# A change to a kernel

A Trainium2 kernel in raw Bass. Each change is traced through the code before it is run; then its result is given, and at the end why.

## The inputs

The reference program's inputs, by name, type and shape:

~~~text
x: float32 [6250, 128]
src: int32 [200000]
dst: int32 [200000]
edge_weight: float32 [200000]
L0_gnn_weight: float32 [3, 128, 128]
L0_gnn_w_ih: float32 [384, 128]
L0_gnn_w_hh: float32 [384, 128]
L0_gnn_b_ih: float32 [384]
L0_gnn_b_hh: float32 [384]
L1_gnn_W0: float32 [128, 128]
L1_gnn_b0: float32 [128]
L1_gnn_W1: float32 [128, 128]
L1_gnn_b1: float32 [128]
L1_gnn_W2: float32 [128, 128]
L1_gnn_b2: float32 [128]
~~~

## The kernel

This version passes the check below. Parts that the changes do not touch are left out, as marked.

~~~python
from contextlib import ExitStack
import concourse.bass as bass
from concourse import mybir
# ... lines 4 to 9 stand in the diff
N_NODES = 6250
N_EDGES = 200000
N_LAYERS = 3
# ... lines 13 to 20 left out
TILES = -(-N_NODES // P)
NODES = TILES * P
# ... lines 23 to 25 left out
GW = NODES // GROUPS
# ... lines 27 to 29 left out
SLABS = 7
SH = TILES // SLABS
ROW = TILES * SUB
# ... lines 33 to 42 stand in the diff
STRIPS_PER_GATHER = WIN * LANES // SUB
BATCHES_PER_GATHER = STRIPS_PER_GATHER * STRIP_BATCHES
EB = 125
BLOCKS = N_EDGES // EB
# ... lines 47 to 53 stand in the diff
        def sb(name, shape, dt=F32):
            return ctx.enter_context(nc.sbuf_tensor(name, shape, dt))
        def sem(name):
            return ctx.enter_context(nc.semaphore(name))
        adj_w = nc.dram_tensor("adj_w", [SIZE + P], F32).ap()
        adj_c = nc.dram_tensor("adj_c", [SIZE + P], F32).ap()
        adj_h = nc.dram_tensor("adj_h", [SIZE], F16).ap()
        def strip_rows(adj):
            return adj[0:SIZE].rearrange("(u p e) -> u p e", p=P, e=ROW)
# ... lines 63 to 69 stand in the diff
            return shared[:, NODES + i * GW:NODES + (i + 1) * GW]
        Y = sb("Y", [P, TILES, P])
        ring = sb("ring", [P, SLABS, PARTS, SH, SUB])
        ident = sb("ident", [P, P])
# ... lines 74 to 88 left out
        x_tops = sb("x_tops", [P, GROUPS])
        x_top = sb("x_top", [P, 1])
        bound = sb("bound", [P, 1])
# ... lines 92 to 108 stand in the diff
        dst_r = sb("dst_r", [EB, EB], I32)
        w_r = sb("w_r", [EB, EB])
        same = sb("same", [EB, EB])
        both = sb("both", [EB, EB])
        junk = sb("junk", [EB, EB])
        earlier = sb("earlier", [EB, EB])
        thresholds = sb("thresholds", [EB, STRIPS - 1])
        tjunk = sb("tjunk", [EB, STRIPS - 1])
        row_id = sb("row_id", [EB, 1])
        w_sum = sb("w_sum", [EB, 1])
        count = sb("count", [EB, 1])
        n_before = sb("n_before", [EB, 1])
        lo_i = sb("lo_i", [EB, 1], I32)
# ... lines 122 to 125 left out
        ps = ctx.enter_context(nc.psum_tensor("ps", [P, 8, 512], F32))
        s_const = sem("s_const")
# ... lines 128 to 137 left out
        s_setp = sem("s_setp")
# ... lines 139 to 161 left out
        s_yh = sem("s_yh")
        s_mark = sem("s_mark")
        s_tops = sem("s_tops")
# ... lines 165 to 174 stand in the diff
        s_colv = sem("s_colv")
        s_hot = sem("s_hot")
        s_hotw = sem("s_hotw")
        s_bmm = sem("s_bmm")
        s_bev = sem("s_bev")
# ... lines 180 to 182 left out
        s_mark_dve = sem("s_mark_dve")
        s_mark_pool = sem("s_mark_pool")
        s_mark_pe = sem("s_mark_pe")
# ... lines 186 to 198 stand in the diff
        SET0 = 1
        SET_ALL = SET0 + NC + 3 + 1
        ring_flat = ring[:, :, :, :, :].rearrange("p s u h c -> p (s u h c)")
        def prep(i, dt=F32, width=GATHERS * SLOTS):
            v = ring_flat[0:LANES, i * GATHERS * SLOTS:i * GATHERS * SLOTS + width]
            return v if dt == F32 else v.bitcast(dt)
        def by_window(v, width=SLOTS):
            return v.rearrange("p (g e) -> p g e", e=width)
        strip_w = ring_flat[:, 0:2 * ROW].rearrange("p (b h c) -> p b h c", b=2, h=TILES)
# ... lines 208 to 215 stand in the diff
        Y_low = y_flat[:, NODES // 2:NODES].bitcast(F16).rearrange("p (t f) -> p t f", f=P)
        out_buf = ring_flat[:, 0:NODES].rearrange("p (t f) -> p t f", f=P)
        def group(t, g):
            return t[:, bass.ds(g * GW, GW)]
        def tile_cols(t, n=1):
            return slice(t * P, (t + n) * P)
# ... lines 222 to 227 stand in the diff
            sp.dma_start(w_raw[:, 0:3, :], w_ih.rearrange("(c p) f -> p c f", p=P)).then_inc(s_in, 16)
            sp.dma_start(w_raw[:, 3:6, :], w_hh.rearrange("(c p) f -> p c f", p=P)).then_inc(s_in, 16)
# ... lines 230 to 241 stand in the diff
                with sp.Fori(0, GATHERS) as t:
                    for b in range(STRIPS_PER_GATHER):
                        u = STRIPS_PER_GATHER * t + b
                        sp.wait_ge(s_bev, 2 * BUFS + 2 * STRIP_BATCHES * (u + 1))
                        for adj, strip in ((adj_w, strip_w), (adj_h, strip_h)):
                            sp.dma_start(strip_rows(adj)[bass.ds(u, 1), :, :].rearrange("o p e -> (o p) e"),
                                         strip[:, b, :, :].rearrange("p h c -> p (h c)"))\
                              .then_inc(s_strip[b], 16)
                        sp.wait_ge(s_strip[b], 32 * (t + 1))
                        sp.sem_inc(s_sfree, 1)
            with sp.Else():
                sp.wait_ge(s_zfill, 1)
# ... lines 254 to 257 left out
                with sp.Fori(0, BLOCKS) as b:
                    edges = bass.ds(b * EB, EB)
                    sp.wait_ge(s_bv, START + BV * b)
                    cols = [(src_c, src), (dst_c, dst)]
                    for k, (t, a) in enumerate(cols):
                        sp.dma_start(t[:, :], a[edges].rearrange("(p o) -> p o", o=1)).then_inc(s_ld[k], 16)
# ... lines 264 to 266 left out
                sp.wait_ge(s_scattered, START + BLOCKS)
            sp.sem_inc(s_built, 1)
            def stream(adj, dest, first):
                with sp.Fori(0, N_LAYERS) as l:
                    with sp.Fori(0, GROUPS) as g:
                        n = (first + l) * GROUPS + g
                        for s in range(SLABS):
                            sp.wait_ge(s_used, SLABS * n + s + 1)
# ... lines 275 to 282 left out
            for j, (c, n) in enumerate(CHUNKS):
                sp.wait_ge(s_outa, j + 1)
# ... lines 285 to 287 left out
                else:
                    sp.dma_start(out[FULL * P:N_NODES, :], out_buf[0:TAIL, FULL, :]).then_inc(s_out, 16)
            sp.wait_ge(s_out, 16 * NC)
        @block.gpsimd
        def _(pool):
            pool.memset(ident[:, :], 0.0).then_inc(s_const, 1)
            pool.memset(earlier[:, :], 1.0).then_inc(s_const, 1)
            pool.wait_ge(s_const, 2)
            pool.affine_select(out=ident[:, :], in_=ident[:, :], compare_op=ALU.not_equal, fill=1.0,
                               base=0, pattern=[[-1, P]], channel_multiplier=1).then_inc(s_const, 1)
            pool.affine_select(out=earlier[:, :], in_=earlier[:, :], compare_op=ALU.is_gt, fill=0.0,
                               base=0, pattern=[[-1, EB]], channel_multiplier=1).then_inc(s_const, 1)
            pool.iota(thresholds[:, :], pattern=[[SUB, STRIPS - 1]], base=SUB, channel_multiplier=0,
                      allow_small_or_imprecise_dtypes=True).then_inc(s_const, 1)
            pool.iota(row_id[:, :], pattern=[[0, 1]], base=0, channel_multiplier=1,
                      allow_small_or_imprecise_dtypes=True).then_inc(s_const, 1)
            pool.memset(eps_t[:, :], EPS).then_inc(s_const, 1)
            pool.memset(averager[:, :], 1.0 / P).then_inc(s_const, 1)
            pool.memset(x_tops[:, :], NORM_BOUND).then_inc(s_const, 1)
            pool.iota(bases[:, :], pattern=[[WIN * LANES, GATHERS]], base=0, channel_multiplier=WIN,
# ... lines 308 to 341 stand in the diff
                    pool.wait_ge(s_bv, START + BV * (b + 1))
                    pool.sem_inc(s_mark_pool, 1)
                    for adj, val, s in ((adj_w, w_sum, s_scw), (adj_c, count, s_scc)):
                        pool.indirect_dma_start(out=adj.rearrange("(e o) -> e o", o=1),
                                                out_offset=bass.IndirectOffsetOnAxis(ap=cell[:, 0:1], axis=0),
                                                in_=val[:, :], in_offset=None, compute_op=ALU.add).then_inc(s, 16)
                    pool.wait_ge(s_scw, 16 * (b + 1))
                    pool.wait_ge(s_scc, 16 * (b + 1))
                    pool.sem_inc(s_scattered, 1)
        @block.tensor
        def _(pe):
            pe.sem_inc(s_used, SLABS)
            pe.sem_inc(s_evac, FREE)
            pe.sem_inc(s_gate, FREE)
            for s in (s_gv, s_rz, s_n, s_ye, s_bv, s_scattered):
                pe.sem_inc(s, START)
            pe.sem_inc(s_bmm, BUFS)
            pe.sem_inc(s_bev, 2 * BUFS)
            pe.sem_inc(s_sfree, AHEAD)
            pe.sem_inc(s_cent, AHEAD)
            pe.sem_inc(s_std, AHEAD)
            pe.wait_ge(s_const, N_CONST)
            pe.wait_ge(s_in, 16 * N_IN)
            for j, (c, n) in enumerate(CHUNKS):
                if j >= 2:
                    pe.wait_ge(s_setv, SET0 + j - 1)
                for k in range(n):
                    mm = pe.transpose(ps[:, 6 + j % 2, k * P:(k + 1) * P], Y[:, c + k, :], ident[:, :])
                mm.then_inc(s_setp, 1)
            for j in range(9):
                mm = pe.transpose(ps[:, j // 4, (j % 4) * P:(j % 4 + 1) * P], w_raw[:, j, :], ident[:, :])
            mm.then_inc(s_setp, 1)
            pe.wait_ge(s_setv, SET_ALL)
            def node_major(layer, w):
                for j, (c, n) in enumerate(CHUNKS):
                    pe.wait_ge(s_ye, START + NC * layer + max(j - 1, 0))
                    for k in range(n):
                        mm = pe.matmul(ps[:, 6 + j % 2, k * P:(k + 1) * P], xT[:, tile_cols(c + k)], w,
                                       start=True, stop=True)
                    mm.then_inc(s_yp, 1)
                pe.wait_ge(s_ye, START + NC * layer + NC)
                pe.sem_inc(s_mark_pe, 1)
            def aggregate(n, bank, last=True):
                pe.wait_ge(s_evac, n + 1)
                for s in range(SLABS):
                    pe.wait_ge(s_slab[s], 16 * (n + 1))
                    for k in range(SH):
                        h = s * SH + k
                        mm = pe.matmul(ps[:, bank, 0:GW], Y[:, h, :], ring[:, s, :, k, :],
                                       start=(h == 0), stop=(last and h == TILES - 1))
                    mm.then_inc(s_used, 1)
            def gates(n, par, g):
                xg = xT[:, bass.ds(g * GW, GW)]
                pe.wait_ge(s_evac, FREE + n + 1)
                pe.wait_ge(s_rz, START + 2 * n)
                pe.wait_ge(s_gv, START + GV * n)
                for bank, c in ((2, 0), (3, 1)):
                    pe.matmul(ps[:, bank, 0:GW], wT[:, c, :], aggS[par], start=True, stop=False)
# ... lines 400 to 433 stand in the diff
                n0 = l * GROUPS
                pe.wait_ge(s_gv, START + GV * n0)
                node_major(l, gw[:, bass.ds(l, 1), :].rearrange("p o f -> p (o f)"))
# ... lines 437 to 465 left out
            with pe.If(fits):
                with pe.Fori(0, N_LAYERS) as l:
# ... lines 468 to 473 left out
                    pe.transpose(ps[:, 3, 0:P], w_row[:, :], ident[:, :]).then_inc(s_bnd, 1)
                    pe.wait_ge(s_sc, SC * l + 9)
                    for j, (c, n) in enumerate(CHUNKS):
                        pe.wait_ge(s_ye, START + NC * layer + max(j - 3, 0))
                        for k in range(n):
                            mm = pe.matmul(ps[:, 4 + j % 4, k * P:(k + 1) * P], xT[:, tile_cols(c + k)], wcur[:, :],
                                           start=True, stop=True)
                        mm.then_inc(s_yp, 1)
                    pe.wait_ge(s_ye, START + NC * layer + NC)
                    pe.sem_inc(s_mark_pe, 1)
                    with pe.Fori(0, GROUPS // 2) as i:
                        for par in range(2):
                            n = n0 + 2 * i + par
                            pe.wait_ge(s_evac, n + 1)
                            for s in range(SLABS):
                                pe.wait_ge(s_slab[s], 16 * (n + 1))
                                for k in range(SH):
                                    for part in (Y_high, Y_low):
                                        mm = pe.matmul(ps[:, par, 0:GW], part[:, s * SH + k, :], ring_h[:, s, :, k, :],
                                                       start=(s == 0 and k == 0 and part is Y_high), stop=False)
                                mm.then_inc(s_used, 1)
# ... lines 495 to 510 left out
            for j, (c, n) in enumerate(CHUNKS):
# ... lines 512 to 514 left out
                for k in range(n):
                    mm = pe.transpose(ps[:, 4 + j % 4, k * P:(k + 1) * P], xT[:, tile_cols(c + k)], ident[:, :])
                mm.then_inc(s_outp, 1)
        @block.scalar
        def _(act):
# ... lines 520 to 523 left out
            for k, b in enumerate((b0, b1, b2)):
                act.dma_start(bg[:, k:k + 1], b.rearrange("(p o) -> p o", o=1)).then_inc(s_in, 16)
            def evac(n, par):
                act.wait_ge(s_used, SLABS * (n + 2))
                act.wait_ge(s_gate, n + 1)
                act.activation(aggS[par], ps[:, par, 0:GW], ACT.Copy).then_inc(s_evac, 1)
# ... lines 530 to 534 left out
                act.wait_ge(s_gv, START + GV * n + 2)
                act.activation(n_t, t_t, ACT.Tanh).then_inc(s_n, 1)
# ... lines 537 to 557 stand in the diff
                evac(n0, 0)
                with act.Fori(0, GROUPS // 2 - 1) as i:
# ... lines 560 to 567 left out
            def layer_norm(which):
                with act.Fori(0, GROUPS) as g:
                    act.wait_ge(s_cent, AHEAD + which * GROUPS + g + 1)
                    act.activation(group(y_flat, g), group(xT, g), ACT.Square).then_inc(s_sq, 1)
# ... lines 572 to 578 left out
            with act.Fori(0, GROUPS) as g:
                act.wait_ge(s_norm, g + 1)
                act.activation(group(resT, g), group(xT, g), ACT.Copy).then_inc(s_res, 1)
            with act.If(fits):
                with act.Fori(0, N_LAYERS) as l:
                    for j, (c, n) in enumerate(CHUNKS):
                        act.wait_ge(s_yp, NC * (N_LAYERS + l) + j + 1)
# ... lines 586 to 604 left out
            for j, (c, n) in enumerate(CHUNKS):
                act.wait_ge(s_outp, j + 1)
                act.activation(out_buf[:, c:c + n, :],
                               ps[:, 4 + j % 4, 0:n * P].rearrange("p (t f) -> p t f", f=P), ACT.Copy)\
                   .then_inc(s_outa, 1)
        @block.vector
        def _(dve):
            dve.memset(Y[:, FULL, :], 0.0).then_inc(s_setv, 1)
            for j, (c, n) in enumerate(CHUNKS):
                dve.wait_ge(s_setp, j + 1)
                dve.tensor_copy(xT[:, tile_cols(c, n)], ps[:, 6 + j % 2, 0:n * P]).then_inc(s_setv, 1)
            dve.wait_ge(s_setp, NC + 1)
            for j in range(3):
                n = min(4, 9 - 4 * j)
                dve.tensor_copy(wT[:, 4 * j:4 * j + n, :], ps[:, j, 0:n * P].rearrange("p (c f) -> p c f", f=P))\
                   .then_inc(s_setv, 1)
# ... lines 621 to 688 stand in the diff
                    for s in s_ld:
                        dve.wait_ge(s, 16 * (b + 1))
                    dve.wait_ge(s_scattered, START + b)
                    done = [0]
                    def step(ins):
                        done[0] += 1
                        ins.then_inc(s_bv, 1)
                        if done[0] < BV:
                            dve.wait_ge(s_bv, START + BV * b + done[0])
                    strip, major, minor, col, rep, keep, m1, m2 = (scal[:, i:i + 1] for i in range(8))
                    step(dve.tensor_scalar(same[:, :], src_r[:, :], src_c[:, 0:1], None, ALU.is_equal))
                    step(dve.scalar_tensor_tensor(out=both[:, :], in0=dst_r[:, :], scalar=dst_c[:, 0:1], in1=same[:, :],
                                                  op0=ALU.is_equal, op1=ALU.mult))
# ... lines 702 to 707 left out
                    step(dve.tensor_scalar(tjunk[:, :], thresholds[:, :], m1, 0.0, ALU.is_le, ALU.add,
                                           accum_out=strip))
# ... lines 710 to 723 left out
                    dve.sem_inc(s_mark_dve, 1)
# ... lines 725 to 729 left out
            def take_node_major(layer):
                for j, (c, n) in enumerate(CHUNKS):
                    dve.wait_ge(s_yp, NC * layer + j + 1)
                    dve.tensor_copy(Y[:, c:c + n, :], ps[:, 6 + j % 2, 0:n * P].rearrange("p (c f) -> p c f", f=P))\
                       .then_inc(s_ye, 1)
            with dve.Fori(0, N_LAYERS) as l:
                take_node_major(l)
                with dve.Fori(0, GROUPS) as g:
# ... lines 738 to 742 left out
                    dve.scalar_tensor_tensor(out=t_t, in0=ps[:, 5, 0:GW], scalar=bhh[:, 2:3], in1=r_t,
                                             op0=ALU.add, op1=ALU.mult).then_inc(s_gv, 1)
                    dve.wait_ge(s_gv, START + GV * n + 1)
                    dve.scalar_tensor_tensor(out=t_t, in0=ps[:, 4, 0:GW], scalar=bih[:, 2:3], in1=t_t,
                                             op0=ALU.add, op1=ALU.add).then_inc(s_gv, 1)
                    dve.wait_ge(s_n, START + n + 1)
                    dve.tensor_tensor(xg, xg, n_t, ALU.subtract).then_inc(s_gv, 1)
# ... lines 750 to 753 left out
                    dve.tensor_tensor(xg, xg, n_t, ALU.add).then_inc(s_gv, 1)
            def layer_norm(which):
                with dve.Fori(0, GROUPS) as g:
                    dve.tensor_tensor(group(xT, g), group(xT, g), group(resT, g), ALU.add).then_inc(s_sum, 1)
# ... lines 758 to 763 left out
                with dve.Fori(0, GROUPS) as g:
                    n = which * GROUPS + g
                    dve.wait_ge(s_std, AHEAD + n + 1)
                    dve.reciprocal(group(y_flat, g), group(y_flat, g)).then_inc(s_rec, 1)
                    dve.wait_ge(s_rec, n + 1)
                    dve.tensor_tensor(group(xT, g), group(xT, g), group(y_flat, g), ALU.mult).then_inc(s_norm, 1)
            dve.wait_ge(s_gv, START + GV * N_LAYERS * GROUPS)
            layer_norm(0)
            with dve.If(fits):
                with dve.Fori(0, N_LAYERS) as l:
# ... lines 774 to 776 left out
                    def sc_step(ins, wait=True):
                        scaled[0] += 1
                        ins.then_inc(s_sc, 1)
                        if wait:
                            dve.wait_ge(s_sc, SC * l + scaled[0])
                    def one(t):
# ... lines 783 to 794 left out
                    sc_step(dve.tensor_copy(bcur[:, :], bg[:, bass.ds(l, 1)]), wait=False)
                    assert scaled[0] == SC
                    for j, (c, n) in enumerate(CHUNKS):
                        dve.wait_ge(s_yh, NC * l + j + 1)
                        dve.tensor_tensor(Y_low[:, c:c + n, :],
                                          ps[:, 4 + j % 4, 0:n * P].rearrange("p (t f) -> p t f", f=P),
                                          Y_high[:, c:c + n, :], ALU.subtract).then_inc(s_ye, 1)
                    with dve.Fori(0, GROUPS) as g:
                        dve.wait_ge(s_evac, FREE + layer * GROUPS + g + 1)
                        dve.sem_inc(s_mark, 1)
                        dve.tensor_reduce(x_tops[:, bass.ds(g, 1)], group(xT, g), mybir.AxisListType.X, ALU.max)\
                           .then_inc(s_tops, 1)
                    dve.wait_ge(s_tops, (l + 1) * GROUPS)
            with dve.Else():
                with dve.Fori(0, N_LAYERS) as l:
                    dve.wait_ge(s_evac, FREE + (N_LAYERS + l) * GROUPS)
                    dve.tensor_copy(wcur[:, :], wT[:, bass.ds(6 + l, 1), :].rearrange("p o f -> p (o f)")).then_inc(s_cur, 1)
                    dve.tensor_copy(bcur[:, :], bg[:, bass.ds(l, 1)]).then_inc(s_cur, 1)
                    take_node_major(N_LAYERS + l)
# ... lines 814 to 820 stand in the diff
    import concourse.bacc as _bacc
# ... lines 822 to 827 stand in the diff
        arrays[f"in_{name}"] = a
        args.append(nc.dram_tensor(f"in_{name}", a.shape, _mybir.dt.from_np(a.dtype), kind="ExternalInput").ap())
    args.append(nc.dram_tensor("out_0", (N_NODES, P), _mybir.dt.float32, kind="ExternalOutput").ap())
    gnn_program(nc, *args)
    r = _run(nc, [arrays], core_ids=[0])
    return r.results[0]["out_0"]
~~~

## The check

Each version is built for the chip and then run in the instruction-level simulator with its race detector on. The run must end, and the outputs must be finite and agree with the reference within bounds. A version can fail by a data race, a semaphore race, a deadlock, NaN or inf, wrong values, a read of memory that it has not written, or a refusal by the build. The simulator fills memory that was never written with NaN and refuses most reads of bytes that still belong to an earlier tile.

## Change 1, to the kernel above

~~~diff
--- before.py
+++ after.py
@@ -4,6 +4,7 @@
 F32 = mybir.dt.float32
 I32 = mybir.dt.int32
 F16 = mybir.dt.float16
+BF16 = mybir.dt.bfloat16
 ALU = mybir.AluOpType
 ACT = mybir.ActivationFunctionType
 P = 128
@@ -33,10 +34,13 @@
 SIZE = STRIPS * P * ROW
 WIN = 2
 SLOTS = P
+SHARE = SLOTS // WIN
 LANES = 112
 GATHERS = NODES // WIN // LANES
 WINDOWS = GATHERS * LANES
-KEYS = WIN * TILES
+FOREIGN = P
+PREPS = 4
+PG = GATHERS // PREPS
 BATCH = 4
 BUFS = 4
 STRIP_BATCHES = SUB // WIN // BATCH
@@ -47,7 +51,7 @@
 CHUNK = 4
 CHUNKS = [(c, min(CHUNK, TILES - c)) for c in range(0, TILES, CHUNK)]
 NC = len(CHUNKS)
-def gnn_program(nc, x, src, dst, edge_weight, gnn_w, w_ih, w_hh, b_ih, b_hh,
+def gnn_program(nc, x, src, dst, firsts, edge_weight, gnn_w, w_ih, w_hh, b_ih, b_hh,
                 W0, b0, W1, b1, W2, b2, out):
     ctx = ExitStack()
     with ctx:
@@ -63,7 +67,7 @@
         def strips(adj):
             return adj[0:SIZE].rearrange("(u p h c) -> p u h c", p=P, h=TILES, c=SUB)
         xT = sb("xT", [P, NODES])
-        shared = sb("shared", [P, 3 * WINDOWS])
+        shared = sb("shared", [P, 3 * (WINDOWS + LANES)])
         columns = shared[:, :].rearrange("p (k w) -> p k w", k=3)
         resT = shared[:, 0:NODES]
         def gate_buffer(i):
@@ -92,17 +96,27 @@
         expo = sb("expo", [P, 1], I32)
         scale = sb("scale", [P, 1], I32)
         unscale = sb("unscale", [P, 1], I32)
-        firsts = nc.dram_tensor("firsts", [BLOCKS], I32).ap()
         bases = sb("bases", [LANES, GATHERS])
         n_blocks = sb("n_blocks", [LANES, GATHERS])
         in_block = sb("in_block", [LANES, GATHERS])
         block_i = sb("block_i", [LANES, GATHERS], I32)
-        start_i = sb("start_i", [LANES, GATHERS], I32)
-        covered = sb("covered", [LANES, 1])
+        starts = sb("starts", [LANES, GATHERS])
+        starts_i = sb("starts_i", [LANES, GATHERS], I32)
+        below = sb("below", [LANES, WIN + 1, GATHERS])
+        places = sb("places", [LANES, WIN, GATHERS])
+        degrees = sb("degrees", [LANES, WIN, GATHERS])
+        take = sb("take", [LANES, WIN, GATHERS + 2])
+        take_i = sb("take_i", [LANES, WIN, GATHERS + 2], I32)
+        take_now = sb("take_now", [LANES, WIN], I32)
+        slot_lo = sb("slot_lo", [LANES, WIN, GATHERS + 1])
+        slot_hi = sb("slot_hi", [LANES, WIN, GATHERS + 1])
+        disorder = sb("disorder", [LANES, PREPS])
+        covered = sb("covered", [LANES, 2])
+        slot_iota = sb("slot_iota", [LANES, SHARE])
         ones = sb("ones", [LANES, 1])
         flag = sb("flag", [1, 1], I32)
         iota_lo = sb("iota_lo", [P, P])
-        iota_key = sb("iota_key", [P, KEYS])
+        iota_key = sb("iota_key", [P, TILES])
         src_c = sb("src_c", [EB, 1], I32)
         dst_c = sb("dst_c", [EB, 1], I32)
         src_r = sb("src_r", [EB, EB], I32)
@@ -165,10 +179,12 @@
         s_out = sem("s_out")
         s_first = sem("s_first")
         s_pv = sem("s_pv")
-        s_rows = sem("s_rows")
-        s_wdst = sem("s_wdst")
+        s_rows = [sem(f"s_rows{c}") for c in range(PREPS)]
+        s_wdst = [sem(f"s_wdst{c}") for c in range(PREPS)]
+        s_take = sem("s_take")
         s_wsrc = sem("s_wsrc")
         s_wwgt = sem("s_wwgt")
+        s_key = sem("s_key")
         s_cov = sem("s_cov")
         s_flag = sem("s_flag")
         s_colp = sem("s_colp")
@@ -186,13 +202,21 @@
         GV = 5
         BV = 19
         N_IN = 17
-        N_CONST = 13
+        N_CONST = 17
         AHEAD = 2
-        PREP_CNT = 1 + GATHERS
-        PREP_START = PREP_CNT + 2 + 4
-        PREP_COVER = PREP_START + 4
-        PREP_ALL = PREP_COVER + 4
-        COL_BANKS = 3 * GATHERS // 4
+        KEY_STEPS = 7
+        QUARTER = BATCHES_PER_GATHER // 4
+        BLOCK_STEPS, START_STEPS, DEGREE_STEPS = PG + 2, 4, 9
+        order = [("block", 0)]
+        for c in range(1, PREPS):
+            order += [("block", c), ("start", c - 1)] + ([("degree", c - 2)] if c > 1 else [])
+        order += [("start", PREPS - 1), ("degree", PREPS - 2), ("degree", PREPS - 1)]
+        BLOCKS_READY, STARTS_READY, steps = {}, {}, 1
+        for kind, c in order:
+            steps += {"block": BLOCK_STEPS, "start": START_STEPS, "degree": DEGREE_STEPS}[kind]
+            if kind != "degree":
+                (BLOCKS_READY if kind == "block" else STARTS_READY)[c] = steps
+        PREP_ALL = steps + 9
         START = 1
         FREE = 2
         SC = 9
@@ -208,8 +232,21 @@
         strip_h = ring_flat[:, 2 * ROW:3 * ROW].bitcast(F16).rearrange("p (b h c) -> p b h c", b=2, h=TILES)
         y_flat = Y[:, :, :].rearrange("p t f -> p (t f)")
         hot_lo = y_flat[:, 0:BUFS * BATCH * P].rearrange("p (b w l) -> p b w l", b=BUFS, w=BATCH)
-        hot_key = y_flat[:, BUFS * BATCH * P:BUFS * BATCH * (P + 2 * KEYS)].rearrange(
-            "p (b w k x) -> p b w k x", b=BUFS, w=BATCH, k=2)
+        after_lo = BUFS * BATCH * P
+        hot_key = y_flat[:, after_lo:after_lo + BUFS * BATCH * TILES].rearrange("p (b w x) -> p b w x", b=BUFS, w=BATCH)
+        after_key = after_lo + BUFS * BATCH * TILES
+        hot_weight = y_flat[:, after_key:after_key + BUFS * BATCH * TILES]\
+            .rearrange("p (b w x) -> p b w x", b=BUFS, w=BATCH)
+        after_weight = after_key + BUFS * BATCH * TILES
+        bits_lo, bits_key = (
+            y_flat[:, start:start + BUFS * BATCH * width].bitcast(BF16)
+            .rearrange("p (b w x h) -> p b w x h", b=BUFS, w=BATCH, h=2)[:, :, :, :, 1]
+            for start, width in ((0, P), (after_lo, TILES)))
+        def stage(i, dt=F32):
+            v = y_flat[0:LANES, after_weight + i * SLOTS:after_weight + (i + 1) * SLOTS]
+            return v if dt == F32 else v.bitcast(dt)
+        src_now, weight_now, key_now, lo_now, int_now, from_lo, to_hi = range(7)
+        COLUMN_BANK = 2 * ((2 * QUARTER + 1) % BUFS)
         ring_h = ring_flat[:, 0:SLABS * GW * SH // 2].bitcast(F16).rearrange(
             "p (s u h c) -> p s u h c", s=SLABS, u=PARTS, h=SH)
         Y_high = y_flat[:, 0:NODES // 2].bitcast(F16).rearrange("p (t f) -> p t f", f=P)
@@ -222,6 +259,8 @@
         block = ctx.enter_context(nc.Block())
         @block.sync
         def _(sp):
+            sp.dma_start(prep(4, I32, BLOCKS), firsts.rearrange("(o b) -> o b", o=1).to_broadcast([LANES, BLOCKS]))\
+              .then_inc(s_first, 16)
             sp.wait_ge(s_setv, 1)
             sp.dma_start(Y[:, 0:FULL, :], x[0:FULL * P, :].rearrange("(t p) f -> p t f", p=P)).then_inc(s_in, 16)
             sp.dma_start(Y[0:TAIL, FULL, :], x[FULL * P:N_NODES, :]).then_inc(s_in, 16)
@@ -230,12 +269,6 @@
             for k, w in enumerate((W0, W1, W2)):
                 sp.dma_start(w_raw[:, 6 + k, :], w).then_inc(s_in, 16)
             sp.dma_start(gw[:, :, :], gnn_w.rearrange("l i o -> i l o")).then_inc(s_in, 16)
-            with nc.allow_non_contiguous_dma(reason="one destination of each block"):
-                sp.dma_start(firsts.rearrange("(b o) -> b o", o=1),
-                             dst.rearrange("(b e) -> b e", e=EB)[:, 0:1]).then_inc(s_first, 16)
-            sp.wait_ge(s_first, 16)
-            sp.dma_start(prep(4, I32, BLOCKS), firsts.rearrange("(o b) -> o b", o=1).to_broadcast([LANES, BLOCKS]))\
-              .then_inc(s_first, 16)
             sp.wait_ge(s_flag, 1)
             fits = sp.value_load(flag[0:1, 0:1], min_val=0, max_val=1)
             with sp.If(fits):
@@ -308,34 +341,75 @@
                       allow_small_or_imprecise_dtypes=True).then_inc(s_const, 1)
             pool.iota(iota_lo[:, :], pattern=[[1, P]], base=0, channel_multiplier=0,
                       allow_small_or_imprecise_dtypes=True).then_inc(s_const, 1)
-            pool.iota(iota_key[:, :], pattern=[[1, KEYS]], base=0, channel_multiplier=0,
+            pool.iota(iota_key[:, :], pattern=[[1, TILES]], base=-FOREIGN, channel_multiplier=0,
+                      allow_small_or_imprecise_dtypes=True).then_inc(s_const, 1)
+            pool.iota(slot_iota[:, :], pattern=[[1, SHARE]], base=0, channel_multiplier=0,
                       allow_small_or_imprecise_dtypes=True).then_inc(s_const, 1)
             pool.memset(ones[:, :], 1.0).then_inc(s_const, 1)
-            pool.wait_ge(s_pv, PREP_CNT + 2)
+            pool.memset(take[:, :, :], 0.0).then_inc(s_const, 1)
+            pool.memset(slot_lo[:, :, :], 0.0).then_inc(s_const, 1)
+            pool.memset(slot_hi[:, :, :], 0.0).then_inc(s_const, 1)
             rows = by_window(prep(3, I32, GATHERS * EB), EB)
-            for g in range(GATHERS):
-                pool.indirect_dma_start(out=rows[:, g, :], out_offset=None, in_=dst.rearrange("(b e) -> b e", e=EB),
-                                        in_offset=bass.IndirectOffsetOnAxis(ap=block_i[:, g:g + 1], axis=0))\
-                    .then_inc(s_rows, 16)
-            pool.wait_ge(s_pv, PREP_START)
-            for i, arr, dt, s in ((1, dst, I32, s_wdst), (0, src, I32, s_wsrc), (2, edge_weight, F32, s_wwgt)):
-                for g in range(GATHERS):
-                    pool.indirect_dma_start(out=by_window(prep(i, dt))[:, g, :], out_offset=None,
-                                            in_=arr.rearrange("(e o) -> e o", o=1),
-                                            in_offset=bass.IndirectOffsetOnAxis(ap=start_i[:, g:g + 1], axis=0))\
-                        .then_inc(s, 16)
+            def gather_blocks(c):
+                pool.wait_ge(s_pv, BLOCKS_READY[c])
+                for g in range(c * PG, (c + 1) * PG):
+                    pool.indirect_dma_start(out=rows[:, g, :], out_offset=None, in_=dst.rearrange("(b e) -> b e", e=EB),
+                                            in_offset=bass.IndirectOffsetOnAxis(ap=block_i[:, g:g + 1], axis=0))\
+                        .then_inc(s_rows[c], 16)
+            def gather_destinations(c):
+                pool.wait_ge(s_pv, STARTS_READY[c])
+                for g in range(c * PG, (c + 1) * PG):
+                    pool.indirect_dma_start(out=by_window(prep(1, I32))[:, g, :], out_offset=None,
+                                            in_=dst.rearrange("(e o) -> e o", o=1),
+                                            in_offset=bass.IndirectOffsetOnAxis(ap=starts_i[:, g:g + 1], axis=0))\
+                        .then_inc(s_wdst[c], 16)
+            gather_blocks(0)
+            for c in range(1, PREPS):
+                gather_blocks(c)
+                gather_destinations(c - 1)
+            gather_destinations(PREPS - 1)
             pool.wait_ge(s_flag, 1)
             fits = pool.value_load(flag[0:1, 0:1], min_val=0, max_val=1)
             with pool.If(fits):
-                pool.wait_ge(s_colv, COL_BANKS)
+                def gather(arr, dt, to, s):
+                    for d in range(WIN):
+                        pool.indirect_dma_start(out=stage(to, dt)[:, d * SHARE:(d + 1) * SHARE], out_offset=None,
+                                                in_=arr.rearrange("(e o) -> e o", o=1),
+                                                in_offset=bass.IndirectOffsetOnAxis(ap=take_now[:, d:d + 1], axis=0))\
+                            .then_inc(s, 16)
+                def gather_sources(t):
+                    pool.tensor_copy(take_now[:, :].rearrange("p (d o) -> p d o", o=1), take_i[:, :, bass.ds(t, 1)])\
+                        .then_inc(s_take, 1)
+                    pool.wait_ge(s_take, t + 1)
+                    pool.sem_inc(s_mark_pool, 1)
+                    gather(src, I32, src_now, s_wsrc)
+                pool.wait_ge(s_pv, PREP_ALL)
+                pool.wait_ge(s_setp, NC)
+                gather_sources(0)
+                gather(edge_weight, F32, weight_now, s_wwgt)
+                pool.wait_ge(s_key, KEY_STEPS)
+                pool.wait_ge(s_colp, 1)
+                pool.wait_ge(s_wwgt, 16 * WIN)
+                gather_sources(1)
+                gather(edge_weight, F32, weight_now, s_wwgt)
                 with pool.Fori(0, GATHERS) as t:
+                    pool.wait_ge(s_colv, t + 1)
                     for k in range(BATCHES_PER_GATHER):
+                        if k == QUARTER:
+                            pool.wait_ge(s_key, KEY_STEPS * (t + 2))
+                            pool.wait_ge(s_wwgt, 16 * WIN * (t + 2))
+                            pool.sem_inc(s_mark_pool, 1)
+                            gather_sources(t + 2)
+                        if k == 2 * QUARTER:
+                            pool.wait_ge(s_colp, t + 2)
+                            pool.sem_inc(s_mark_pool, 1)
+                            gather(edge_weight, F32, weight_now, s_wwgt)
                         n = BATCHES_PER_GATHER * t + k
                         pool.wait_ge(s_hot, 2 * n + 1)
                         pool.sem_inc(s_mark_pool, 1)
                         weight = columns[:, 2, bass.ds(BATCH * n, BATCH)].rearrange("p (w o) -> p w o", o=1)
-                        pool.tensor_tensor(hot_key[:, k % BUFS, :, 1, :], hot_key[:, k % BUFS, :, 0, :],
-                                           weight.to_broadcast([P, BATCH, KEYS]), ALU.mult).then_inc(s_hotw, 1)
+                        pool.tensor_tensor(hot_weight[:, k % BUFS, :, :], hot_key[:, k % BUFS, :, :],
+                                           weight.to_broadcast([P, BATCH, TILES]), ALU.mult).then_inc(s_hotw, 1)
             with pool.Else():
                 pool.wait_ge(s_zero, 16 * 2 * STRIPS)
                 with pool.Fori(0, BLOCKS) as b:
@@ -400,34 +474,40 @@
                     pe.matmul(ps[:, bank, 0:GW], wT[:, 3 + c, :], xg, start=False, stop=True)
                 pe.matmul(ps[:, 4, 0:GW], wT[:, 2, :], aggS[par], start=True, stop=True)
                 pe.matmul(ps[:, 5, 0:GW], wT[:, 5, :], xg, start=True, stop=True).then_inc(s_gate, 1)
-            pe.wait_ge(s_pv, PREP_COVER)
-            pe.matmul(ps[0:1, 4, 0:1], covered[:, :], ones[:, :], start=True, stop=True).then_inc(s_cov, 1)
             pe.wait_ge(s_pv, PREP_ALL)
-            pe.wait_ge(s_wwgt, 16 * GATHERS)
+            for c in range(2):
+                mm = pe.matmul(ps[0:1, 4, 0:1], covered[:, c:c + 1], ones[:, :], start=(c == 0), stop=(c == 1))
+            mm.then_inc(s_cov, 1)
             pe.wait_ge(s_flag, 1)
-            for j in range(COL_BANKS):
-                kind, first = divmod(4 * j, GATHERS)
-                values = by_window(prep((5, 1, 2)[kind]))
-                if j >= 4:
-                    pe.wait_ge(s_colv, j - 3)
-                for k in range(4):
-                    mm = pe.transpose(ps[:, j % 4, k * LANES:(k + 1) * LANES], values[:, first + k, :],
-                                      ident[0:LANES, 0:LANES])
-                mm.then_inc(s_colp, 1)
             fits = pe.value_load(flag[0:1, 0:1], min_val=0, max_val=1)
             with pe.If(fits):
-                pe.wait_ge(s_colv, COL_BANKS)
+                def slots_to_partitions(t, bank):
+                    pe.wait_ge(s_key, KEY_STEPS * (t + 1))
+                    pe.wait_ge(s_wwgt, 16 * WIN * (t + 1))
+                    for kind, v in enumerate((key_now, lo_now, weight_now)):
+                        mm = pe.transpose(ps[:, bank, kind * LANES:(kind + 1) * LANES], stage(v), ident[0:LANES, 0:LANES])
+                    mm.then_inc(s_colp, 1)
+                slots_to_partitions(0, COLUMN_BANK)
+                pe.wait_ge(s_colv, 1)
                 with pe.Fori(0, GATHERS) as t:
                     for k in range(BATCHES_PER_GATHER):
                         n = BATCHES_PER_GATHER * t + k
+                        if k == 2 * QUARTER:
+                            pe.wait_ge(s_bev, 2 * (n + 2))
+                            slots_to_partitions(t + 1, COLUMN_BANK)
+                        if k == 2 * QUARTER + 1:
+                            pe.wait_ge(s_colv, t + 2)
+                        buf = k % BUFS
+                        pe.wait_ge(s_hot, 2 * n + 2)
                         pe.wait_ge(s_hotw, n + 1)
-                        pe.wait_ge(s_hot, 2 * n + 2)
                         pe.wait_ge(s_bev, 2 * (n + 1))
-                        for w in range(BATCH):
-                            place = ps[:, 2 * (k % BUFS) + w // 2, (w % 2) * 256:(w % 2) * 256 + 2 * KEYS]
-                            mm = pe.matmul(place, hot_lo[:, k % BUFS, w, :],
-                                           hot_key[:, k % BUFS, w, :, :].rearrange("p k x -> p (k x)"),
-                                           start=True, stop=True)
+                        for lo, key, kind in ((bits_lo, bits_key, 0), (hot_lo, hot_weight, 1)):
+                            for w in range(BATCH):
+                                for d in range(WIN):
+                                    slots = slice(d * SHARE, (d + 1) * SHARE)
+                                    at = (kind * BATCH + w) * TILES
+                                    mm = pe.matmul(ps[:, 2 * buf + d, at:at + TILES], lo[slots, buf, w, :],
+                                                   key[slots, buf, w, :], start=True, stop=True)
                         mm.then_inc(s_bmm, 1)
             pe.wait_ge(s_built, 1)
             with pe.Fori(0, N_LAYERS) as l:
@@ -537,21 +617,26 @@
             act.wait_ge(s_flag, 1)
             fits = act.value_load(flag[0:1, 0:1], min_val=0, max_val=1)
             with act.If(fits):
+                def take_columns(t):
+                    act.wait_ge(s_colp, t + 1)
+                    act.activation(columns[:, :, bass.ds(LANES * t, LANES)],
+                                   ps[:, COLUMN_BANK, 0:3 * LANES].rearrange("p (k w) -> p k w", k=3), ACT.Copy)\
+                       .then_inc(s_colv, 1)
+                take_columns(0)
                 with act.Fori(0, GATHERS) as t:
                     for k in range(BATCHES_PER_GATHER):
+                        if k == 2 * QUARTER:
+                            take_columns(t + 1)
                         n = BATCHES_PER_GATHER * t + k
                         b, part = divmod(k, STRIP_BATCHES)
                         if part == 0:
                             act.wait_ge(s_sfree, STRIPS_PER_GATHER * t + b + 1)
                         act.wait_ge(s_bmm, BUFS + n + 1)
-                        banks = ps[:, 2 * (k % BUFS):2 * (k % BUFS) + 2, :].rearrange("p b (w x) -> p (b w) x", w=2)
-                        for kind in range(2):
-                            strip = (strip_h, strip_w)[kind]
+                        for kind, strip in enumerate((strip_h, strip_w)):
                             cells = strip[:, b, :, part * BATCH * WIN:(part + 1) * BATCH * WIN]
-                            act.activation(
-                                cells.rearrange("p h (w d) -> p w d h", d=WIN),
-                                banks[:, :, kind * KEYS:(kind + 1) * KEYS].rearrange("p w (d h) -> p w d h", d=WIN),
-                                ACT.Copy).then_inc(s_bev, 1)
+                            sums = ps[:, 2 * (k % BUFS):2 * (k % BUFS) + WIN, kind * BATCH * TILES:(kind + 1) * BATCH * TILES]
+                            act.activation(cells.rearrange("p h (w d) -> p d w h", d=WIN),
+                                           sums.rearrange("p d (w h) -> p d w h", h=TILES), ACT.Copy).then_inc(s_bev, 1)
             act.wait_ge(s_setv, SET_ALL)
             with act.Fori(0, N_LAYERS) as l:
                 n0 = l * GROUPS
@@ -621,68 +706,104 @@
             dve.tensor_tensor(brz[:, :], bih[:, 0:2], bhh[:, 0:2], ALU.add).then_inc(s_setv, 1)
             dve.wait_ge(s_const, N_CONST)
             prepared = [0]
-            def prep_step(ins, wait=True):
+            def prep_step(ins):
                 prepared[0] += 1
                 ins.then_inc(s_pv, 1)
-                if wait:
-                    dve.wait_ge(s_pv, prepared[0])
-            dve.wait_ge(s_first, 32)
+                dve.wait_ge(s_pv, prepared[0])
+            dve.wait_ge(s_first, 16)
             firsts_f = prep(5, F32, BLOCKS)
             prep_step(dve.tensor_copy(firsts_f, prep(4, I32, BLOCKS)))
-            for g in range(GATHERS):
-                prep_step(dve.tensor_scalar(prep(0, F32, BLOCKS), firsts_f, bases[:, g:g + 1], 0.0, ALU.is_lt, ALU.add,
-                                            accum_out=n_blocks[:, g:g + 1]))
-            prep_step(dve.tensor_scalar(n_blocks[:, :], n_blocks[:, :], -1.0, 0.0, ALU.add, ALU.max))
-            prep_step(dve.tensor_copy(block_i[:, :], n_blocks[:, :]))
-            dve.wait_ge(s_rows, 16 * GATHERS)
             rows = by_window(prep(3, I32, GATHERS * EB), EB)
-            below = by_window(prep(5, F32, GATHERS * EB), EB)
-            base_of = bases[:, :].rearrange("p (g o) -> p g o", o=1)
-            prep_step(dve.tensor_tensor(below, rows, base_of.to_broadcast([LANES, GATHERS, EB]), ALU.is_lt))
-            prep_step(dve.tensor_reduce(in_block[:, :], below, mybir.AxisListType.X, ALU.add))
-            prep_step(dve.scalar_tensor_tensor(out=in_block[:, :], in0=n_blocks[:, :], scalar=float(EB),
-                                               in1=in_block[:, :], op0=ALU.mult, op1=ALU.add))
-            prep_step(dve.tensor_scalar(start_i[:, :], in_block[:, :], float(N_EDGES - SLOTS), None, ALU.min))
-            assert prepared[0] == PREP_START
-            dve.wait_ge(s_wdst, 16 * GATHERS)
-            rel, inside = prep(3), prep(4)
-            prep_step(dve.tensor_tensor(by_window(rel), by_window(prep(1, I32)),
-                                        base_of.to_broadcast([LANES, GATHERS, SLOTS]), ALU.subtract))
-            prep_step(dve.tensor_scalar(inside, rel, 0.0, None, ALU.is_ge))
-            prep_step(dve.scalar_tensor_tensor(out=prep(5), in0=rel, scalar=float(WIN), in1=inside,
-                                               op0=ALU.is_lt, op1=ALU.mult))
-            prep_step(dve.tensor_tensor_reduce(inside, inside, prep(5), 1.0, 0.0, ALU.mult, ALU.add, covered[:, :]))
-            assert prepared[0] == PREP_COVER
+            def base_of(part, width):
+                return bases[:, part].rearrange("p (g o) -> p g o", o=1).to_broadcast([LANES, PG, width])
+            def prepare_block(c, part):
+                for g in range(c * PG, (c + 1) * PG):
+                    prep_step(dve.tensor_scalar(prep(0, F32, BLOCKS), firsts_f, bases[:, g:g + 1], 0.0, ALU.is_lt,
+                                                ALU.add, accum_out=n_blocks[:, g:g + 1]))
+                prep_step(dve.tensor_scalar(n_blocks[:, part], n_blocks[:, part], -1.0, 0.0, ALU.add, ALU.max))
+                prep_step(dve.tensor_copy(block_i[:, part], n_blocks[:, part]))
+            def prepare_start(c, part):
+                dve.wait_ge(s_rows[c], 16 * PG)
+                less = by_window(prep(4, F32, PG * EB), EB)
+                prep_step(dve.tensor_tensor(less, rows[:, part, :], base_of(part, EB), ALU.is_lt))
+                prep_step(dve.tensor_reduce(in_block[:, part], less, mybir.AxisListType.X, ALU.add))
+                prep_step(dve.scalar_tensor_tensor(out=starts[:, part], in0=n_blocks[:, part], scalar=float(EB),
+                                                   in1=in_block[:, part], op0=ALU.mult, op1=ALU.add))
+                prep_step(dve.tensor_scalar(starts_i[:, part], starts[:, part], float(N_EDGES - SLOTS), None, ALU.min))
+            def prepare_degree(c, part):
+                dve.wait_ge(s_wdst[c], 16 * PG)
+                rel, less = by_window(prep(2, F32, PG * SLOTS)), by_window(prep(4, F32, PG * SLOTS))
+                prep_step(dve.tensor_tensor(rel, by_window(prep(1, I32))[:, part, :], base_of(part, SLOTS),
+                                            ALU.subtract))
+                for d in range(WIN + 1):
+                    prep_step(dve.tensor_scalar(less, rel, float(d), None, ALU.is_lt))
+                    prep_step(dve.tensor_reduce(below[:, d, part], less, mybir.AxisListType.X, ALU.add))
+                falls = less[:, :, 0:SLOTS - 1]
+                prep_step(dve.tensor_tensor(falls, rel[:, :, 0:SLOTS - 1], rel[:, :, 1:SLOTS], ALU.is_gt))
+                prep_step(dve.tensor_scalar(falls, falls, 1.0, 0.0, ALU.mult, ALU.add, accum_out=disorder[:, c:c + 1]))
+            for kind, c in order:
+                part = slice(c * PG, (c + 1) * PG)
+                {"block": prepare_block, "start": prepare_start, "degree": prepare_degree}[kind](c, part)
+            real = slice(0, GATHERS)
+            prep_step(dve.tensor_scalar(starts[:, :], starts[:, :], float(N_EDGES - SLOTS), None, ALU.min))
+            prep_step(dve.tensor_tensor(places[:, :, :], below[:, 0:WIN, :],
+                                        starts[:, :].rearrange("p (o g) -> p o g", o=1)
+                                        .to_broadcast([LANES, WIN, GATHERS]), ALU.add))
+            prep_step(dve.tensor_tensor(degrees[:, :, :], below[:, 1:WIN + 1, :], below[:, 0:WIN, :], ALU.subtract))
+            prep_step(dve.tensor_scalar(take[:, :, real], places[:, :, :], float(N_EDGES - SHARE), None, ALU.min))
+            prep_step(dve.tensor_copy(take_i[:, :, :], take[:, :, :]))
+            prep_step(dve.tensor_tensor(slot_lo[:, :, real], places[:, :, :], take[:, :, real], ALU.subtract))
+            prep_step(dve.tensor_tensor(slot_hi[:, :, real], slot_lo[:, :, real], degrees[:, :, :], ALU.add))
+            prep_step(dve.tensor_scalar(degrees[:, :, :], degrees[:, :, :], float(SHARE), 0.0, ALU.min, ALU.add,
+                                        accum_out=covered[:, 0:1]))
+            prep_step(dve.tensor_scalar(disorder[:, :], disorder[:, :], float(-1), 0.0, ALU.mult, ALU.add,
+                                        accum_out=covered[:, 1:2]))
+            assert prepared[0] == PREP_ALL
             dve.wait_ge(s_cov, 1)
             dve.tensor_scalar(flag[:, :], ps[0:1, 4, 0:1], float(N_EDGES), None, ALU.is_equal).then_inc(s_flag, 1)
-            dve.wait_ge(s_wsrc, 16 * GATHERS)
-            prep_step(dve.tensor_scalar(prep(4, I32), prep(0, I32), 7, None, ALU.logical_shift_right))
-            prep_step(dve.scalar_tensor_tensor(out=prep(5), in0=rel, scalar=float(TILES), in1=prep(4, I32),
-                                               op0=ALU.mult, op1=ALU.add))
-            prep_step(dve.tensor_scalar(prep(4, I32), prep(0, I32), P - 1, None, ALU.bitwise_and))
-            prep_step(dve.tensor_copy(prep(1), prep(4, I32)))
-            assert prepared[0] == PREP_ALL
-            for j in range(COL_BANKS):
-                kind, first = divmod(4 * j, GATHERS)
-                dve.wait_ge(s_colp, j + 1)
-                dve.tensor_copy(columns[:, kind, first * LANES:(first + 4) * LANES], ps[:, j % 4, 0:4 * LANES])\
-                   .then_inc(s_colv, 1)
-            dve.wait_ge(s_colv, COL_BANKS)
+            dve.wait_ge(s_flag, 1)
             fits = dve.value_load(flag[0:1, 0:1], min_val=0, max_val=1)
             with dve.If(fits):
+                def by_share(v):
+                    return v.rearrange("p (d e) -> p d e", e=SHARE)
+                def make_keys(t):
+                    made = [0]
+                    def key_step(ins):
+                        made[0] += 1
+                        ins.then_inc(s_key, 1)
+                        dve.wait_ge(s_key, KEY_STEPS * t + made[0])
+                    def edge_of(bounds):
+                        return bounds[:, :, bass.ds(t, 1)].to_broadcast([LANES, WIN, SHARE])
+                    slot = slot_iota[:, :].rearrange("p (o e) -> p o e", o=1).to_broadcast([LANES, WIN, SHARE])
+                    key_step(dve.tensor_tensor(by_share(stage(from_lo)), slot, edge_of(slot_lo), ALU.is_ge))
+                    key_step(dve.tensor_tensor(by_share(stage(to_hi)), slot, edge_of(slot_hi), ALU.is_lt))
+                    key_step(dve.tensor_tensor(stage(to_hi), stage(to_hi), stage(from_lo), ALU.mult))
+                    dve.wait_ge(s_wsrc, 16 * WIN * (t + 1))
+                    key_step(dve.tensor_scalar(stage(int_now, I32), stage(src_now, I32), 7, None,
+                                               ALU.logical_shift_right))
+                    key_step(dve.scalar_tensor_tensor(out=stage(key_now), in0=stage(to_hi), scalar=float(-FOREIGN),
+                                                      in1=stage(int_now, I32), op0=ALU.mult, op1=ALU.add))
+                    key_step(dve.tensor_scalar(stage(int_now, I32), stage(src_now, I32), P - 1, None, ALU.bitwise_and))
+                    key_step(dve.tensor_copy(stage(lo_now), stage(int_now, I32)))
+                    assert made[0] == KEY_STEPS
+                make_keys(0)
                 with dve.Fori(0, GATHERS) as t:
+                    dve.wait_ge(s_colv, t + 1)
                     for k in range(BATCHES_PER_GATHER):
+                        if k == QUARTER:
+                            dve.wait_ge(s_colp, t + 1)
+                            make_keys(t + 1)
                         n = BATCHES_PER_GATHER * t + k
                         dve.wait_ge(s_bmm, n + 1)
                         def column(kind, width):
                             c = columns[:, kind, bass.ds(BATCH * n, BATCH)].rearrange("p (w o) -> p w o", o=1)
                             return c.to_broadcast([P, BATCH, width])
-                        dve.tensor_tensor(hot_key[:, k % BUFS, :, 0, :],
-                                          iota_key[:, :].rearrange("p (o x) -> p o x", o=1).to_broadcast([P, BATCH, KEYS]),
-                                          column(0, KEYS), ALU.is_equal).then_inc(s_hot, 1)
-                        dve.tensor_tensor(hot_lo[:, k % BUFS, :, :],
-                                          iota_lo[:, :].rearrange("p (o x) -> p o x", o=1).to_broadcast([P, BATCH, P]),
-                                          column(1, P), ALU.is_equal).then_inc(s_hot, 1)
+                        for hot, iota, kind, width in ((hot_key, iota_key, 0, TILES), (hot_lo, iota_lo, 1, P)):
+                            values = iota[:, :].rearrange("p (o x) -> p o x", o=1).to_broadcast([P, BATCH, width])
+                            dve.tensor_tensor(hot[:, k % BUFS, :, :], values, column(kind, width), ALU.is_equal)\
+                               .then_inc(s_hot, 1)
+                dve.wait_ge(s_wsrc, 16 * WIN * (GATHERS + 2))
+                dve.wait_ge(s_wwgt, 16 * WIN * (GATHERS + 2))
             with dve.Else():
                 dve.memset(ring_flat[:, 0:ROW], 0.0).then_inc(s_zfill, 1)
                 with dve.Fori(0, BLOCKS) as b:
@@ -814,7 +935,7 @@
             dve.wait_ge(s_evac, FREE + 2 * N_LAYERS * GROUPS)
             dve.wait_ge(s_res, GROUPS)
             layer_norm(1)
-_INS = ['x', 'src', 'dst', 'edge_weight', 'L0_gnn_weight', 'L0_gnn_w_ih', 'L0_gnn_w_hh', 'L0_gnn_b_ih', 'L0_gnn_b_hh',
+_INS = ['x', 'src', 'dst', 'firsts', 'edge_weight', 'L0_gnn_weight', 'L0_gnn_w_ih', 'L0_gnn_w_hh', 'L0_gnn_b_ih', 'L0_gnn_b_hh',
         'L1_gnn_W0', 'L1_gnn_b0', 'L1_gnn_W1', 'L1_gnn_b1', 'L1_gnn_W2', 'L1_gnn_b2']
 def kernel(**inputs):
     import numpy as _np
@@ -822,6 +943,7 @@
     from concourse import mybir as _mybir
     from concourse.bass_utils import run_bass_kernel_spmd as _run
     nc = _bacc.Bacc("TRN2", target_bir_lowering=False, num_devices=1)
+    inputs["firsts"] = inputs["dst"][::EB]
     arrays, args = {}, []
     for name in _INS:
         a = _np.ascontiguousarray(inputs[name])
~~~

### Trace

1. The diff, in order.
- Constants: BF16, SHARE=64, PREPS=4, PG=7. KEYS is gone and FOREIGN=128 is new.
- `firsts` becomes an input. `shared` grows to 3*(WINDOWS+LANES).
- New small SBUF tensors. `iota_key` shrinks to TILES.
- `s_rows` and `s_wdst` become lists. `s_take` and `s_key` are new.
- N_CONST is 17, and the step tables (`order`, BLOCKS_READY, STARTS_READY, PREP_ALL) are recomputed.
- Y gets `hot_key`, `hot_weight`, bf16 views and seven `stage` buffers. COLUMN_BANK is new.
- SP loads `firsts` first.
- Pool: constants, pipelined gathers, and per-trip source and weight gathers.
- PE: two-term coverage, per-trip transposes, and split matmuls into two banks.
- ACT takes the columns and evacuates a new layout.
- DVE: new preparation, `make_keys`, and final DMA waits.
- The host computes `dst[::EB]`.

2. Sizes. TILES=49, NODES=6272, GATHERS=6272/2/112=28 and WINDOWS=3136. `strip_w` has b=2, which fits SUB=112: 2 strips per gather, STRIP_BATCHES=14, BATCHES_PER_GATHER=28, QUARTER=7, COLUMN_BANK=2*(15%4)=6. In Y: hot_lo takes 0..2048, hot_key ends at 2832, hot_weight at 3616, and the stages at 3616+7*128=4512, below 6272. SBUF growth is about 3.3 KB, of which `shared` is 1344 bytes. `columns` is 3248 wide per kind, so the extra trip 28 ends at 29*112=3248 exactly.

3. Are the constants counted? Thirteen existed. `slot_iota`, `take`, `slot_lo` and `slot_hi` make 17. DVE waits for N_CONST before it writes `take[:, :, real]`, so the zero padding is in place.

4. DVE step counts. Block: 7+2=9. Start: 4. Degree: 1+6+2=9. The tail has nine steps, from the `starts` min to `covered[:, 1:2]`. With the initial copy these match the tables and the assert.

5. Can the pipelined preparation deadlock? DVE runs block0, block1, start0, block2, start1, degree0 and so on. Pool runs blocks(0), blocks(1), dest(0), blocks(2), dest(1). start0 waits on `s_rows[0]`, which needs only BLOCKS_READY[0]; degree0 waits on `s_wdst[0]`, which needs STARTS_READY[0]. Each request precedes its consumer. Each chunk has its own semaphore, waited at the full 16*7, so the Trainium skill's warning on shared DMA semaphores is met.

6. Buffer aliasing in the ring. firsts_f in prep(5) survives all block steps, while `less` uses prep(4) only after the initial copy has consumed the integer firsts. rel is in prep(2), destinations in prep(1), rows in prep(3), scratch in prep(0). All DMAs into them are waited before the flag, and the strips overlay the ring only after the flag.

7. Values. For node base+d, places = start + count below. take is clamped to 199936, and slot_lo = places - take. For padding nodes, start=199872, below=128, places=200000, slot_lo=slot_hi=64, so no slot is chosen. Trips 28 and 29 gather from index 0, in bounds; slot_lo=slot_hi=0 at index 28 chooses none. An owned slot has key -128+(src>>7), matching iota -128..-80; a foreign one has 0..48, which never matches. Coverage is min(degree,64) summed, minus disorder: exact below 2^24 in fp32. Otherwise the Else path runs.

8. First trips of the stages. Pool waits `s_pv` PREP_ALL and `s_setp` NC, so PE has finished reading x from Y. gather 0 posts 32 on each of s_wsrc and s_wwgt. DVE make_keys(0) raises s_key to 7 after s_wsrc 32. PE transposes after s_key 7 and s_wwgt 32. Pool then waits s_key 7, s_colp 1 and s_wwgt 32 before it rewrites `take_now`, src_now and weight_now. Nobody still reads the old contents.

9. Middle trip t. At k=7 DVE waits `s_colp` t+1, so key_now and lo_now may be rewritten, then waits s_wsrc 32*(t+2). That gather was issued on trip t-1 at k=7, or before the loop for t=0. Pool at k=7 waits s_key 7*(t+2) and s_wwgt 32*(t+2), so `take_now` is free. At k=14 it waits s_colp t+2 and reloads the weights, using `take_now` of t+2, still unchanged. PE at k=14 needs keys from k=7, weights issued on t-1, and batch 11 evacuated. No edge runs backward, so no cycle.

10. Last trip, t=27. make_keys(28) needs s_wsrc 32*29, supplied on trip 26. gather_sources(29) uses index 29 of 30. Totals reach 32*30, which equals DVE's final waits `16 * WIN * (GATHERS + 2)` before Y is reused.

11. Is bank 6 safe for the transposes? They come before batch 14, whose buffer is 2 (banks 4,5). Bank 6 belongs to buffer 3. s_bev at 2*(n+2) means batch n-3 = 11 is evacuated (8+2*12 within the trip equals 2*(14+2)). PE waits `s_colv` t+2 at k=15 before batch 15 writes banks 6 and 7. ACT takes the columns before its batch 14 evacuation, so both sides agree.

12. Do two row tiles share a bank? The Trainium skill's PSUM page says different row tiles may not access one bank at the same time. Here `2 * buf + d` gives rows 0-63 one bank and rows 64-127 the other; both start at legal row positions 0 and 64. Matmuls complete in program order by the TensorE page, so the increment on the last covers all sixteen. Offsets end at 8*49=392, under 512. start=True clears bits, not finished neighbours' data.

13. bf16 views. Index 1 of each 2-byte pair is the high half of an fp32 0.0 or 1.0, which is bf16 0 or 1. Counts remain exact in fp32 PSUM. The 2-byte start is element-aligned.

14. ACT layout. cells `p d w h` and sums `p d w h` are both [128,2,4,49]; column 2w+d is node d of window w. Two s_bev per batch persist, which SP's wait uses. Hot-buffer reuse: DVE waits s_bmm n+1, Pool s_hot 2n+1 (key is first in the tuple), PE s_hot 2n+2 and s_hotw n+1.

15. `firsts` has its position in both the signature and `_INS`, with dst's dtype. SP's load into prep(4) is waited as s_first 16; the intermediate DRAM copy is gone along with its wait.

16. Weighing. Riskiest is the reuse of bank 6 and the stage buffers across trips, closed by `pe.wait_ge(s_bev, 2 * (n + 2))`, `s_colv` t+2, and Pool's s_key, s_wwgt and s_colp waits. A smaller doubt is the three-dimensional `accum_out` forms, on which the printed lines show no conflict. The forecast is a pass.

Verdict before the run: it passes the check (chance of passing: 80 in 100).

### Result

The version passed the check.

## Why change 1 passed

A near version failed with a semaphore race:

~~~text
SemaphoreRace: DVE (I-4122) waits for semaphore $151 s_rows >= 112, which can be met by Pool (I-553) (incremented it to 16), Pool (I-556) (incremented it to 32), Pool (I-559) (incremented it to 48), Pool (I-562) (incremented it to 64), Pool (I-565) (incremented it to 80), Pool (I-568) (incremented it to 96), Pool (I-571) (incremented it to 112) and also by Pool (I-556) (incremented it to 32), Pool (I-559) (incremented it to 48), Pool (I-562) (incremented it to 64), Pool (I-565) (incremented it to 80), Pool (I-568) (incremented it to 96), Pool (I-571) (incremented it to 112), Pool (I-575) (incremented it to 128): on hardware the wait may pass after either.
~~~

From that version to this one (the hunks that bear on the fault; 6 others are left out):

~~~diff
--- before.py
+++ after.py
@@ -180,6 +180,6 @@
         s_first = sem("s_first")
         s_pv = sem("s_pv")
-        s_rows = sem("s_rows")
-        s_wdst = sem("s_wdst")
+        s_rows = [sem(f"s_rows{c}") for c in range(PREPS)]
+        s_wdst = [sem(f"s_wdst{c}") for c in range(PREPS)]
         s_take = sem("s_take")
         s_wsrc = sem("s_wsrc")
@@ -356,5 +356,5 @@
                     pool.indirect_dma_start(out=rows[:, g, :], out_offset=None, in_=dst.rearrange("(b e) -> b e", e=EB),
                                             in_offset=bass.IndirectOffsetOnAxis(ap=block_i[:, g:g + 1], axis=0))\
-                        .then_inc(s_rows, 16)
+                        .then_inc(s_rows[c], 16)
             def gather_destinations(c):
                 pool.wait_ge(s_pv, STARTS_READY[c])
@@ -363,5 +363,5 @@
                                             in_=dst.rearrange("(e o) -> e o", o=1),
                                             in_offset=bass.IndirectOffsetOnAxis(ap=starts_i[:, g:g + 1], axis=0))\
-                        .then_inc(s_wdst, 16)
+                        .then_inc(s_wdst[c], 16)
             gather_blocks(0)
             for c in range(1, PREPS):
@@ -720,5 +724,5 @@
                 prep_step(dve.tensor_copy(block_i[:, part], n_blocks[:, part]))
             def prepare_start(c, part):
-                dve.wait_ge(s_rows, 16 * (c + 1) * PG)
+                dve.wait_ge(s_rows[c], 16 * PG)
                 less = by_window(prep(4, F32, PG * EB), EB)
                 prep_step(dve.tensor_tensor(less, rows[:, part, :], base_of(part, EB), ALU.is_lt))
@@ -728,5 +732,5 @@
                 prep_step(dve.tensor_scalar(starts_i[:, part], starts[:, part], float(N_EDGES - SLOTS), None, ALU.min))
             def prepare_degree(c, part):
-                dve.wait_ge(s_wdst, 16 * (c + 1) * PG)
+                dve.wait_ge(s_wdst[c], 16 * PG)
                 rel, less = by_window(prep(2, F32, PG * SLOTS)), by_window(prep(4, F32, PG * SLOTS))
                 prep_step(dve.tensor_tensor(rel, by_window(prep(1, I32))[:, part, :], base_of(part, SLOTS),
~~~

The easiest place to break is the pipelined preparation. DVE waits for chunk 0's rows while Pool may already have chunk 1's gathers in flight. `gather_blocks(1)` waits only for `BLOCKS_READY[1]`, which is 19, and DVE reaches 19 before `prepare_start(0)` begins. What keeps it right is `dve.wait_ge(s_rows[c], 16 * PG)` with `.then_inc(s_rows[c], 16)`: only chunk c's seven gathers can raise that semaphore, and 112 is their full total.

The near version had one `s_rows` and waited `16 * (c + 1) * PG`, also 112 for c=0. Its message lists I-553 to I-571, seven increments that reach 112. It also lists a set without I-553 and with I-575, likely the first gather of chunk 1. So the wait could pass while a chunk 0 row was still landing, and the `is_lt` read of `rows` would take stale bytes.

The rule comes from the message. The Trainium skill's DMA page supports it: with two DMAs in flight on one semaphore, the later one's engine completions can fill the count. The `s_wdst` lines had the same form; no message names them, and that race is likely but not run.

On a chip. No chip run of this version is shown, and a pass in the simulator leaves that open.

The trace in hindsight. The forecast was right. Step 5 decided it: "Each chunk has its own semaphore, waited at the full 16*7" is the protection whose absence the near run shows. Step 16 ranked bank 6 and the stage buffers as riskiest and left this out of its list.

Recounted: PREPS of 4 and PG of 7 give 112 per chunk; `s_bev` at 2*(14+2)=32 equals 8+2*12, so batch 11 is evacuated; the columns end at 29*112=3248; the gathers total 32*30=960.

The pass settles, for the simulator only, step 16's doubt over the `accum_out` forms. Step 2 inferred SUB=112 from the `b=2` of `strip_w`, because the line that sets SUB is left out; the counts of 14 and 28 batches, QUARTER and COLUMN_BANK rest on that inference.

To carry over. When DMA gathers are split into pipelined chunks, check whether a later chunk can be issued with nothing ordering it after the wait on an earlier one or after that earlier one's completions. If it can, a running total on one shared semaphore does not identify the earlier chunk, and a semaphore for each chunk in flight, waited at its full total, does.
